# A change to a kernel

A Trainium2 kernel in Tile. Each change is traced through the code before it is run; then its result is given, and at the end why.

## The inputs

The reference program's inputs, by name, type and shape:

~~~text
x: float32 [8, 2048, 64]
adj: int32 [2048, 2048]
L0_gnn_W: float32 [64, 64]
L0_gnn_a: float32 [128, 1]
L0_gnn_node_weights: float32 [2048]
L0_gnn_node_bias: float32 [2048]
L0_gnn_ln_gamma: float32 [64]
L0_gnn_ln_beta: float32 [64]
L1_gnn_w0: float32 [1, 1]
L1_gnn_b0: float32 [1]
L1_gnn_wa: float32 [64]
L1_gnn_ba: float32 [64]
L2_gnn_W_self: float32 [64, 64]
L2_gnn_b_self: float32 [64]
L2_gnn_W_neigh: float32 [64, 64]
L2_gnn_b_neigh: float32 [64]
L2_gnn_ln_gamma: float32 [64]
L2_gnn_ln_beta: float32 [64]
L3_gnn_Wh: float32 [4, 64, 64]
L3_gnn_bh: float32 [4, 64]
L3_gnn_Wo: float32 [64, 256]
L3_gnn_bo: float32 [64]
L3_gnn_gamma: float32 [64]
L3_gnn_beta: float32 [64]
~~~

## The kernel

This version passes the check below. Parts that the changes do not touch are left out, as marked.

~~~python
from contextlib import ExitStack
import concourse.bass as bass
import concourse.tile as tile
from concourse import mybir
from concourse.masks import make_identity
from concourse._compat import with_exitstack
F32 = mybir.dt.float32
BF16 = mybir.dt.bfloat16
F16 = mybir.dt.float16
FP8 = mybir.dt.float8e4
I32 = mybir.dt.int32
U32 = mybir.dt.uint32
# ... lines 13 to 15 left out
PSUM = bass.MemoryType.PSUM
P = 128
# ... lines 18 to 24 left out
def kernel_body(ctx: ExitStack, tc: tile.TileContext, ins: dict, out: bass.AP):
    nc = tc.nc
    x, adj = ins["x"], ins["adj"]
    B, N, D = x.shape
    NT = N // P
    BD = B * D
    NP = B // 2
    CW = 512
    NCH = N // CW
    TPC = CW // P
    HN = ins["L3_gnn_Wh"].shape[0]
    GN = 64
    GB = 32
    NG = P // GN
    GS = 5
    GE = GS * P
    SL = 24
    WINDOWS = [(0, 20), (10, 32), (20, 44), (32, 54), (44, 64)]
    def blocks_of(s):
        a, b = WINDOWS[s]
        return [(k, max(a, k * GB), min(b, (k + 1) * GB)) for k in range(GN // GB) if a < (k + 1) * GB and b > k * GB]
    FIRST_OF = [min(s for s in range(GS) if any(x[0] == k for x in blocks_of(s))) for k in range(GN // GB)]
    LAST_OF = [max(s for s in range(GS) if any(x[0] == k for x in blocks_of(s))) for k in range(GN // GB)]
    TOGETHER = ((0, 3), (1, 4), (2,))
    QS = [(s, x[0]) for s in range(GS) for x in blocks_of(s)]
    NQ = len(QS)
    MID = GS // 2
    FROM = [QS.index((s, WINDOWS[s][0] // GB)) * GB + WINDOWS[s][0] % GB for s in range(GS)]
    def node_block(g, k):
        return slice(g * GN + k * GB, g * GN + (k + 1) * GB)
    const = ctx.enter_context(tc.tile_pool(name="const", bufs=1))
# ... lines 56 to 59 left out
    ones_col = const.tile([P, 1], F32, name="ones_col")
    nc.vector.memset(ones_col, 1.0)
    flag = const.tile([1, 1], I32, name="flag")
    def rows(name, src, pool):
        n = src.shape[0]
        t = pool.tile([P, n], F32, name=name)
        nc.sync.dma_start(t, src.unsqueeze(0).to_broadcast([P, n]))
        return t
    def over(v, shape):
        for _ in shape[1:-1]:
            v = v.unsqueeze(1)
        return v.to_broadcast(shape)
    def along(v):
        return v.unsqueeze(len(v.shape)).to_broadcast([*v.shape, D])
# ... lines 74 to 79 left out
    def transposed(dst, src, psp):
        pt = psp.tile([P, NP, P], F32, name="pt")
        for p in range(NP):
            nc.tensor.transpose(pt[:, p], src[:, 2 * p:2 * p + 2, :].rearrange("p b d -> p (b d)"), ident)
        nc.scalar.copy(dst, pt)
    fast = ExitStack()
    main = fast.enter_context(tc.tile_pool(name="main", bufs=1))
    small = fast.enter_context(tc.tile_pool(name="small", bufs=2))
    dram = fast.enter_context(tc.tile_pool(name="tables", bufs=1, space=bass.MemoryType.DRAM))
# ... lines 89 to 95 left out
        for _ in range(3):
# ... lines 97 to 99 left out
    def norm_stats(chunks):
        n = len(chunks)
        st = small.tile([P, n, NP, 6], F32, name=f"st{n}")
        for c, v in enumerate(chunks):
            for a in range(NP):
                nc.vector.bn_stats(st[:, c, a], v[:, 2 * a:2 * a + 2, :].rearrange("p b d -> p d b"))
        triples = st.rearrange("p n a (k m) -> p (n a k) m", m=3)
        var, rstd, tmp, nmr = (small.tile([P, n * B], F32, name=f"ln_{k}{n}") for k in "vrtm")
        nc.vector.scalar_tensor_tensor(var, triples[:, :, 2], 1.0 / D, eps.to_broadcast(var.shape),
                                       op0=ALU.mult, op1=ALU.add)
        inv_sqrt(rstd, var, tmp)
        nc.vector.scalar_tensor_tensor(nmr, triples[:, :, 1], -1.0, rstd, op0=ALU.mult, op1=ALU.mult)
        return rstd, nmr
    def normed(chunks, stats):
        rstd, nmr = stats
        for c, v in enumerate(chunks):
            for b in range(B):
                k = c * B + b
                nc.scalar.activation(v[:, b], v[:, b], AF.Identity, scale=rstd[:, k:k + 1], bias=nmr[:, k:k + 1])
# ... lines 119 to 124 left out
    X = main.tile([P, NT, B, D], F32, name="X")
# ... lines 126 to 132 left out
    Sel = main.tile([P, NT, NG, NQ, GB], FP8, name="Sel")
# ... lines 134 to 139 left out
    DENSE = 7
    ET = fast.enter_context(tc.tile_pool(name="matrix", bufs=1)).tile([P, NT, DENSE * P], FP8, name="ET")
    def gather(dst, table, it, s, g):
        nc.gpsimd.indirect_dma_start(
            out=dst, out_offset=None, in_=table[:, :],
            in_offset=bass.IndirectOffsetOnAxis(ap=src[:, it, s, g:g + 1], axis=0))
    E = D + 1
# ... lines 147 to 153 left out
    rtab = dram.tile([N + 1, 2 * BD], F32, name="rtab")
    no_row(htab0)
    no_row(rtab)
    l0 = ExitStack()
    wp = l0.enter_context(tc.tile_pool(name="l0w", bufs=1))
# ... lines 159 to 163 left out
    ap_ = adj_.enter_context(tc.tile_pool(name="adjp", bufs=2))
    aps = adj_.enter_context(tc.tile_pool(name="adjps", bufs=2, space=PSUM))
    def load(it):
        at = ap_.tile([P, N], I32, name="at", bufs=3)
# ... lines 168 to 205 left out
    HALF = 2
    def node_products(t0, wk, ps):
        var, rstd, tmp = (wk.tile([P, HALF, B], F32, name=f"h_{k}") for k in "vrt")
        pq = wk.tile([P, HALF, NP, 2, 2], F32, name="pq")
        held = []
# ... lines 211 to 249 left out
    before = aw.tile([P, P], F32, name="before")
    nc.gpsimd.iota(before, pattern=[[1, P]], base=0, channel_multiplier=-1, allow_small_or_imprecise_dtypes=True)
# ... lines 252 to 273 left out
    for it in range(NT):
        at = ats.pop(it) if it in ats else load(it)
        nc.scalar.dma_start(X[:, it], x[:, it * P:(it + 1) * P, :].rearrange("b p d -> p b d"))
        on = ap_.tile([P, N], BF16, name="on")
        nc.scalar.activation(on, at, AF.Sign, bias=minus_half, accum_out=deg[:, it:it + 1])
        key = ap_.tile([P, N], F16, name="key")
# ... lines 280 to 312 left out
        nc.scalar.activation(apart, node_half, AF.Abs, scale=2.0, bias=ends[:, it:it + 1])
        nc.vector.tensor_scalar(SelT[:, it], apart, deg[:, it:it + 1], None, op0=ALU.is_lt, saturate=False)
        pl = plist[:, 1:1 + GS * NG * (SL + 1)].rearrange("p (g l) -> p g l", l=SL + 1)
        ps = plist[:, CW // 2:CW // 2 + GE].rearrange("p (s n) -> p s n", n=P)
# ... lines 317 to 320 left out
        for k in range(GN // GB):
            of = [q for q, x in enumerate(QS) if x[1] == k]
            nc.scalar.activation(Sel[:, it, :, of[0]:of[-1] + 1].rearrange("p g q n -> p q g n"),
                                 ps.rearrange("p s (g k n) -> p s g k n", k=GN // GB, n=GB)[:, FIRST_OF[k]:LAST_OF[k] + 1, :, k],
                                 AF.Copy, saturate=False)
        at_ = ap_.tile([P, GS, NG], F32, name="at_")
        nc.vector.tensor_tensor(at_, place.unsqueeze(2).to_broadcast(at_.shape),
                                pl[:, :, SL].rearrange("p (s g) -> p s g", g=NG), ALU.subtract)
        hit = ap_.tile([P, GS * NG, SL], F32, name="hit")
        nc.vector.tensor_tensor(hit, node_no[:, 0:SL].unsqueeze(1).to_broadcast(hit.shape),
                                at_.rearrange("p s g -> p (s g)").unsqueeze(2).to_broadcast(hit.shape), ALU.subtract)
        nc.vector.scalar_tensor_tensor(hit, hit, 1.0, pl[:, :, 0:SL], op0=ALU.is_equal, op1=ALU.mult)
        nc.vector.tensor_reduce(at_.rearrange("p s g -> p (s g)"), hit, AX.X, ALU.add)
        nc.vector.tensor_scalar(at_, at_, float(N), None, op0=ALU.min)
        nc.vector.tensor_scalar(src[:, it], at_, -1.0, float(N), op0=ALU.mult, op1=ALU.add)
        if it % HALF == HALF - 1:
# ... lines 337 to 344 stand in the diff
    HB = B // 2
    w0 = rows("w0", ins["L1_gnn_w0"].rearrange("a b -> (a b)"), wp)
    bb = rows("bb", ins["L1_gnn_b0"], wp)
    wa = rows("wa", ins["L1_gnn_wa"], wp)
    nc.vector.tensor_scalar_mul(w0, w0, 0.7071067811865476)
# ... lines 350 to 358 left out
    def fetch(it):
# ... lines 360 to 371 left out
        held[it] = hs, pe
    def weights(it):
        hs, pe = held[it]
        wm = wk.tile([P, NG, GS, B], F32, name="wm")
        for g in range(NG):
            nc.vector.tensor_tensor(wm[:, g], pe[:, 0, g], hs[g][:, :, :, 0], ALU.add)
        nc.vector.scalar_tensor_tensor(wm, wm, 0.2, wm, op0=ALU.mult, op1=ALU.max)
        nc.scalar.activation(pe[:, 1], wm, AF.Exp)
    def weigh(it):
        hs, pe = held[it]
        po = ps_o.tile([P, 2, CW], F32, name="po")
        pv = po[:, :, 0:HB * E].rearrange("p j (b e) -> p j b e", e=E)
        for g in range(NG):
            W = wk.tile([P, NQ, B, GB], F32, name="W", bufs=3)
            for k in range(GN // GB):
                of = [q for q, x in enumerate(QS) if x[1] == k]
                ss = [QS[q][0] for q in of]
                shape = [P, len(of), B, GB]
                nc.vector.tensor_tensor(W[:, of[0]:of[-1] + 1], Sel[:, it, g, of[0]:of[-1] + 1].unsqueeze(2).to_broadcast(shape),
                                        pe[:, 1, g, ss[0]:ss[-1] + 1].unsqueeze(3).to_broadcast(shape), ALU.mult)
            for n in range(NQ // 2):
                for t in range(B):
                    j, b = divmod(t, HB)
                    for q in (n, n + NQ // 2):
                        s, k = QS[q]
                        nc.tensor.matmul(pv[node_block(g, k), j, b], W[:, q, t], hs[g][:, s, t, 1:], start=(n == 0 and b == 0),
                                         stop=(n == NQ // 2 - 1 and b == HB - 1))
# ... lines 399 to 406 stand in the diff
    def combine(it):
        po = held.pop(it)
        z = ps_w.tile([P, B, D], F32, name="z")
        nc.vector.tensor_tensor(z.rearrange("p (j b) d -> p j b d", j=2), po[:, :, :, 1:],
                                H[:, it, :, 2:].rearrange("p (j b) d -> p j b d", j=2), ALU.add)
        nc.vector.tensor_tensor(z, z, over(g0, z.shape), ALU.mult)
        nc.vector.tensor_tensor(z, z, over(b0, z.shape), ALU.add)
        e = ps_w.tile([P, B, D], F32, name="e")
        nc.scalar.activation(e, z, AF.Exp)
        zs[it] = z, e
    def activate(it):
        z, e = zs.pop(it)
        nc.vector.scalar_tensor_tensor(X[:, it], e, 1.0, X[:, it], op0=ALU.min, op1=ALU.add)
        nc.vector.scalar_tensor_tensor(X[:, it], z, 0.0, X[:, it], op0=ALU.max, op1=ALU.add)
        if it % 2:
            stats[it - 1] = stats[it] = norm_stats([X[:, it - 1], X[:, it]])
    fs, rs = {}, {}
# ... lines 424 to 435 stand in the diff
        nc.vector.tensor_tensor(e, fs[it].rearrange("p (h b) d -> p h b d", h=2), over(wa, e.shape), ALU.mult)
        nc.scalar.activation(r[:, :, 0], r[:, :, 1], AF.Exp)
    def row_out(it):
        r = rs.pop(it)
        nc.vector.tensor_tensor(r[:, :, 1], fs.pop(it).rearrange("p (h b) d -> p h (b d)", h=2), r[:, :, 0], ALU.mult)
        nc.sync.dma_start(rtab[it * P:(it + 1) * P, :], r.rearrange("p h a n -> p (h a n)"))
# ... lines 442 to 576 stand in the diff
    RD = 2 * HN * NP
    recT = f3w.tile([RD, P], F32, name="recT")
    few = f3w.tile([RD, NT], F32, name="few")
    early = ExitStack()
# ... lines 581 to 588 left out
    mean_row = f3w.tile([P, P], F32, name="mean_row")
    nc.vector.memset(mean_row, 1.0 / (B * P))
    shift = f3w.tile([P, 1], F32, name="shift")
# ... lines 592 to 601 left out
        xTs[it] = hp.tile([P, NP * P], F32, name="xT", bufs=2)
# ... lines 603 to 637 left out
    def set_shifts():
        pm = misc([P, HN])
        nc.tensor.matmul(pm, mean_row, self_sc, start=True, stop=True)
        nc.vector.tensor_scalar(self_sc, pm, -1.0, LEVEL, op0=ALU.mult, op1=ALU.add)
        for h in range(HN):
# ... lines 643 to 695 stand in the diff
        sums, rss, selfs, shown = {}, {}, {}, []
        def newton(st):
            n = st.shape[1]
            triples = st.rearrange("p n a (k m) -> p (n a k) m", m=3)
            var, rstd, tmp, nmr = (small.tile([P, 4 * B], F32, name=f"l2_{k}", bufs=4)[:, 0:n * B] for k in "vrtm")
            nc.vector.scalar_tensor_tensor(var, triples[:, :, 2], 1.0 / D, eps.to_broadcast(var.shape), op0=ALU.mult, op1=ALU.add)
            inv_sqrt(rstd, var, tmp)
            nc.vector.scalar_tensor_tensor(nmr, triples[:, :, 1], -1.0, rstd, op0=ALU.mult, op1=ALU.mult)
            return rstd, nmr
        def take_stats(st, k, v):
            for a in range(NP):
                nc.vector.bn_stats(st[:, k, a], v[:, 2 * a:2 * a + 2, :].rearrange("p b d -> p d b"))
        def scaled(to, v, stats, k, b):
            rstd, nmr = stats
            own = slice(k * B + b, k * B + b + 1)
            nc.scalar.activation(to[:, b], v[:, b], AF.Identity, scale=rstd[:, own], bias=nmr[:, own])
        def both(v, stats, k, b, on_dve):
            rstd, nmr = stats
            for i, b_ in enumerate((b, b + 1, b + B // 2, b + B // 2 + 1)):
                own = slice(k * B + b_, k * B + b_ + 1)
                if i < 4 - on_dve:
                    scaled(v, v, stats, k, b_)
                else:
                    nc.vector.tensor_scalar(v[:, b_], v[:, b_], rstd[:, own], nmr[:, own], op0=ALU.mult, op1=ALU.add)
# ... lines 720 to 722 left out
        def chain(ts, st, left):
            stats = newton(st)
            for _ in range(WAIT if left else 0):
                yield False
# ... lines 727 to 740 stand in the diff
                engine = nc.gpsimd if by_pool else nc.vector
                engine.tensor_tensor(z, z, over(g2, [P, B, D]), ALU.mult)
                engine.tensor_tensor(X[:, t], z, X[:, t], ALU.add)
                if not by_pool:
                    take_stats(st, k, X[:, t])
            if left < 2:
                take_stats(st, 0, X[:, ts[0]])
            stats = newton(st)
            for _ in range(WAIT if left else 0):
                yield False
            for k, t in enumerate(ts):
                for b in range(0, B // 2, 2):
                    both(X[:, t], stats, k, b, 1 if left < 3 else 0)
# ... lines 754 to 757 left out
            show(ts[-1])
        def show(t):
            Xo = ones_x[len(shown) % len(ones_x)]
            shown.append(t)
            nc.gpsimd.tensor_copy(Xo[:, :, 1:], X[:, t, :, 1:])
            nc.sync.dma_start(xtab[t * P:(t + 1) * P, 0:BD // 2], Xo[:, 0:B // 2].rearrange("p b d -> p (b d)"))
            pair_of = xtab[t * P:(t + 1) * P, BD // 2:].rearrange("n (a k d) -> n a k d", k=2, d=D)
            for k_ in range(2):
                nc.sync.dma_start(pair_of[:, :, 1 - k_], Xo[:, B // 2 + k_::2])
        def advance():
            for c in list(chains):
                busy = next(c, None)
                if busy is None:
                    chains.remove(c)
# ... lines 772 to 784 stand in the diff
                together.pop()
                chains.append(chain(ts, st, len(sizes)))
        by_list = list(range(NT - 1, DENSE - 1, -1))
        quads = [(it, c) for it in by_list for c in range(len(TOGETHER))]
        def selection(n):
            if n < len(by_list):
                it = by_list[n]
                selfs[it] = wk.tile([P, NG, NQ, GB], F32, name="self_", bufs=3)
                nc.scalar.activation(selfs[it], Sel[:, it], AF.Copy)
        def fetch(n):
            if n < len(quads):
                it, c = quads[n]
                rss[n] = {}
                for s in TOGETHER[c]:
                    for g in range(NG):
                        rss[n][s, g] = gk.tile([P, BD], F32, name="rs")
                        gather(rss[n][s, g], ytab, it, s, g)
        def add_edges(n):
            it, c = quads[n]
            if c == 0:
                selection(by_list.index(it) + 2)
                sums[it] = pa.tile([P, BD], F32, name="pa")
            for (s, g), rs in rss[n].items():
                for k, _, _ in blocks_of(s):
                    nodes = node_block(g, k)
                    nc.tensor.matmul(sums[it][nodes], selfs[it][:, g, QS.index((s, k))], rs, start=(c == 0), stop=(c == len(TOGETHER) - 1))
            if c == len(TOGETHER) - 1:
                finish(it)
        beside = {**{2 + 4 * h: (prepare, h) for h in range(HN)}, 64: (turn_nodes, 0),
                  **{72 + 8 * h: (own_scores, h) for h in range(HN)}, 104: (set_shifts,)}
        steps = [(it, jt) for it in range(DENSE) for jt in range(NT)]
        LATE, EARLY = 18, 10
        engines = {mybir.EngineType.PE, mybir.EngineType.Activation, mybir.EngineType.DVE, mybir.EngineType.Pool}
        with tc.manual_schedule(engines=engines):
            fetch(0)
            fetch(1)
            selection(0)
            selection(1)
            n = 0
            for k, (it, jt) in enumerate(steps):
# ... lines 825 to 831 stand in the diff
                if k in beside:
                    f, *a = beside[k]
                    f(*a)
                for _ in range(2 if k % 2 == 0 else 1):
                    advance()
                while n < len(quads) and n * (len(steps) - LATE - EARLY) <= (k - LATE) * len(quads):
                    add_edges(n)
                    fetch(n + 2)
                    n += 1
            while chains:
                advance()
    ptab = dram.tile([N, 3 * BD], BF16, name="ptab")
# ... lines 844 to 850 left out
    with early, ExitStack() as heads:
        wk = heads.enter_context(tc.tile_pool(name="f3s", bufs=2))
        gk = heads.enter_context(tc.tile_pool(name="f3g", bufs=11))
        ps_t = heads.enter_context(tc.tile_pool(name="f3pst", bufs=1, space=PSUM))
        ps_s = heads.enter_context(tc.tile_pool(name="f3pss", bufs=2, space=PSUM))
        ps_o = heads.enter_context(tc.tile_pool(name="f3pso", bufs=2, space=PSUM))
# ... lines 857 to 862 left out
        def quarters(W, v, hs):
            pq = ps_s.tile([P, 2, 2, 2, P], F32, name="pscore")
            for n, h in enumerate(hs):
                for k in range(2):
                    own = slice(k * D, (k + 1) * D)
# ... lines 868 to 879 left out
        TURN = (0, 2, 1, 4, 3)
        steps = [(it, g, s) for it in range(NT) for g in range(NG) for s in TURN]
        OPEN, CLOSE = (0, 2), (1, 3)
        def fetch(k):
            it, g, s = steps[k]
            xss[k] = gk.tile([P, BD], F32, name="xs")
            gather(xss[k], xtab, it, s, g)
# ... lines 887 to 908 left out
        def back(k):
            it, g, s = steps[k]
            xs, w = xss.pop(k), ws.pop(k)
            for blk, a, b in blocks_of(s):
                if s == OPEN[blk]:
                    pos[it, g, blk] = ps_o.tile([P, NP, HN, GB], F32, name="po")
                po = pos[it, g, blk]
# ... lines 916 to 933 left out
        def invert(it):
# ... lines 935 to 940 left out
            R = Rs[it] = wk.tile([P, HN, 2, 2, P], F32, name="R", bufs=1)
# ... lines 942 to 946 left out
        def last_invert(it):
# ... lines 948 to 955 left out
            rec = last_recs.rearrange("p h (a k) -> p h a k", k=2)
# ... lines 957 to 965 left out
        def divide(it, h0):
            z = zs[it, h0].rearrange("p j h a n -> p j h (a n)")
            nc.vector.tensor_tensor(z, z, Rs[it][:, h0:h0 + 2].rearrange("p h j a n -> p j h (a n)"), ALU.mult)
        def wo_all(it):
            ph = ps_s.tile([P, 2, CW], F32, name="pscore")
            for h in range(HN):
                z = zs[it, h - h % 2]
                for k in range(2):
                    own = slice(k * D, (k + 1) * D)
# ... lines 975 to 997 left out
        def wo_products(it, h, pool=None):
# ... lines 999 to 1003 left out
        def add_head(it, h, ph):
# ... lines 1005 to 1010 left out
            else:
                so_far = h2s[it]
                h2 = h2s[it] = wk.tile([P, B, D], F32, name="h2")
                HB = B // 2
# ... lines 1015 to 1026 left out
        def pieces(it, eng=nc.gpsimd):
            h2f = h2s[it].rearrange("p b d -> p (b d)")
            hp3 = wk.tile([P, 3, BD], BF16, name="hp3")
            rest = wk.tile([P, BD], F32, name="rest", bufs=1)
            nc.scalar.copy(hp3[:, 0], h2f)
            nc.vector.tensor_tensor(rest, h2f, hp3[:, 0], ALU.subtract)
            nc.scalar.copy(hp3[:, 1], rest)
            eng.tensor_tensor(hp3[:, 2], rest, hp3[:, 1], ALU.subtract)
            nc.sync.dma_start(ptab[it * P:(it + 1) * P, :], hp3.rearrange("p k n -> p (k n)"))
            eng.tensor_tensor(X[:, it], X[:, it], over(b3, [P, B, D]), ALU.add)
# ... lines 1037 to 1039 left out
        def make_bar():
# ... lines 1041 to 1046 left out
            for g in range(NG):
                own = slice(g * GN, (g + 1) * GN)
                for k in range(GN // GB):
                    nc.vector.tensor_copy(bar[own, g, k], not_own[own, k * GB:(k + 1) * GB].unsqueeze(1).to_broadcast([GN, B, GB]))
        def node_side(it, pool, **kw):
            hi = pool.tile([P, 3, BD], BF16, name="hi")
# ... lines 1053 to 1067 left out
        engines = {mybir.EngineType.PE, mybir.EngineType.Activation, mybir.EngineType.DVE, mybir.EngineType.Pool}
        AHEAD = 7
        with tc.manual_schedule(engines=engines):
# ... lines 1071 to 1109 left out
    with ExitStack() as fifth:
        fp = fifth.enter_context(tc.tile_pool(name="f5w", bufs=1))
        gk = fifth.enter_context(tc.tile_pool(name="f5g", bufs=9))
# ... lines 1113 to 1115 left out
        ps_e = fifth.enter_context(tc.tile_pool(name="f5pse", bufs=1, space=PSUM))
        ps_o = fifth.enter_context(tc.tile_pool(name="f5pso", bufs=1, space=PSUM))
        g3 = rows("g3", ins["L3_gnn_gamma"], fp)
        for it in range(2):
# ... lines 1120 to 1125 left out
        hss, hsTs, pes, ws, wxs, zs, stats, sums = ({} for _ in range(8))
        def fetch(u):
            it, s = units[u]
            hs = hss[u] = gk.tile([P, NG, B, E], F32, name="hs")
            for g in range(NG):
                gather(hs[:, g].rearrange("p b e -> p (b e)"), ktab, it, s, g)
# ... lines 1132 to 1192 left out
                sums[it] = ps_o.tile([P, 2, CW], F32, name="po")
# ... lines 1194 to 1210 left out
        def divide(it):
            po = sums.pop(it)[:, :, 0:B // 2 * E].rearrange("p j (a e) -> p j a e", e=2 * E)
            rd = recs[:, it].rearrange("p (j a k) -> p j a k", j=2, a=2)
            for k in range(2):
                nc.vector.reciprocal(rd[:, :, :, k], po[:, :, :, k * (2 * E - 1)])
            z = zs[it] = fk.tile([P, B, D], F32, name="z", bufs=6)
            z4 = z.rearrange("p (j a k) d -> p j a k d", j=2, a=2)
            po = po[:, :, :, 1:1 + P].rearrange("p j a (k d) -> p j a k d", d=D)
            nc.vector.tensor_tensor(z4[:, 0], po[:, 0], along(rd[:, 0]), ALU.mult)
            for k in range(2):
                nc.vector.tensor_tensor(z4[:, 1, :, 1 - k], po[:, 1, :, k], along(rd[:, 1, :, k]), ALU.mult)
            leaky(it)
        def leaky(it):
            nc.vector.scalar_tensor_tensor(zs[it], zs[it], 0.2, zs[it], op0=ALU.mult, op1=ALU.max)
        PAIRED = NT - 2
        triples = {}
        def take_stats(it):
            t0 = it - it % 2 if it < PAIRED else it
            if it == t0:
                triples[t0] = small.tile([P, 2 if it < PAIRED else 1, NP, 6], F32, name=f"st{2 if it < PAIRED else 1}")
            for a in range(NP):
                nc.vector.bn_stats(triples[t0][:, it - t0, a], zs[it][:, 2 * a:2 * a + 2, :].rearrange("p b d -> p d b"))
# ... lines 1233 to 1240 left out
        def normalise(it, b0=0, b1=B):
            t0 = it - it % 2 if it < PAIRED else it
            rstd, nmr = stats[t0]
            for b in range(b0, b1):
                c = (it - t0) * B + b
                v, r, n = zs[it][:, b], rstd[:, c:c + 1], nmr[:, c:c + 1]
                if b % 2 and it >= PAIRED:
                    nc.vector.tensor_scalar(v, v, r, n, op0=ALU.mult, op1=ALU.add)
                else:
                    nc.scalar.activation(v, v, AF.Identity, scale=r, bias=n)
# ... lines 1251 to 1289 left out
        FIRST, TURNED, SCORED = range(3)
# ... lines 1291 to 1317 left out
        with tc.manual_schedule(engines=engines):
# ... lines 1319 to 1343 left out
        nc.tensor.matmul(pb, ones_col, nbad, start=True, stop=True)
# ... lines 1345 to 1349 left out
    with tc.If(bad > 0), ExitStack() as anyway:
        main = anyway.enter_context(tc.tile_pool(name="gmain", bufs=1))
        small = anyway.enter_context(tc.tile_pool(name="gsmall", bufs=2))
# ... lines 1353 to 1360 left out
        X = main.tile([P, NT, B, D], F32, name="X")
# ... lines 1362 to 1367 left out
        r_deg = main.tile([P, NT], F32, name="r_deg")
# ... lines 1369 to 1371 left out
        with tc.tile_pool(name="adjp", bufs=3) as ap_, tc.tile_pool(name="adjps", bufs=4, space=PSUM) as aps:
            for it in range(NT):
                at = ap_.tile([P, N], I32, name="at")
# ... lines 1375 to 1388 left out
                own = ap_.tile([P, P], F32, name="own")
# ... lines 1390 to 1427 left out
            wk = l0.enter_context(tc.tile_pool(name="l0k", bufs=5))
# ... lines 1429 to 1514 left out
                        rec = wk.tile([D, CW], F32, name="rec", tag="t2")
# ... lines 1516 to 1538 left out
            wp = l1.enter_context(tc.tile_pool(name="l1w", bufs=1))
            wk = l1.enter_context(tc.tile_pool(name="l1k", bufs=2))
            ps = l1.enter_context(tc.tile_pool(name="l1ps", bufs=3, space=PSUM))
            pa = l1.enter_context(tc.tile_pool(name="l1pa", bufs=4, space=PSUM))
# ... lines 1543 to 1548 left out
            R = wp.tile([P, NT, 2, 2, HB * D], F32, name="R")
            pc = [pa.tile([1, HB * D], F32, name="pa") for _ in range(2)]
# ... lines 1551 to 1590 left out
                    po = pa.tile([P, 2, HB * D], F32, name="pa")
# ... lines 1592 to 1597 left out
                    rec = wk.tile([P, HB * D], F32, name="rec")
# ... lines 1599 to 1604 left out
            wp = l2.enter_context(tc.tile_pool(name="l2w", bufs=1))
            wk = l2.enter_context(tc.tile_pool(name="l2k", bufs=2))
            ps = l2.enter_context(tc.tile_pool(name="l2ps", bufs=2, space=PSUM))
            pa = l2.enter_context(tc.tile_pool(name="l2pa", bufs=4, space=PSUM))
            Wsn = wp.tile([P, 2, P], F32, name="Wsn")
# ... lines 1610 to 1617 left out
            S = wp.tile([P, NT, B, D], F32, name="S")
            Y = wp.tile([P, NT, BD], F32, name="Y")
            for t in range(NT):
                xT = wk.tile([P, NP, P], F32, name="xT")
                transposed(xT, X[:, t], ps)
                for g in range(NP // 2):
                    py = pa.tile([P, 2, 2, P], F32, name="pa")
# ... lines 1625 to 1634 left out
                po = pa.tile([P, BD], F32, name="pa")
# ... lines 1636 to 1687 left out
            bias = wp.tile([D, HN + 1], F32, name="bias")
# ... lines 1689 to 1706 left out
                    xT = wp.tile([P, N], F32, name="xT")
# ... lines 1708 to 1721 left out
                            nc.tensor.matmul(ph[:, q], state["xT"][k * D:(k + 1) * D, ts],
                                             WhT[k * D:(k + 1) * D, h * D:(h + 1) * D], start=True, stop=True)
# ... lines 1724 to 1742 left out
                        pa = ps_a.tile([P, CW], F32, name="pa")
# ... lines 1744 to 1760 left out
                    po = ps_o.tile([P, CW], F32, name="po")
# ... lines 1762 to 1768 left out
                    rec = wk.tile([D, CW], F32, name="rec", bufs=1)
# ... lines 1770 to 1823 left out
~~~

## The check

Each version is built for the chip and then run in the instruction-level simulator with its race detector on. The run must end, and the outputs must be finite and agree with the reference within bounds. A version can fail by a data race, a semaphore race, a deadlock, NaN or inf, wrong values, a read of memory that it has not written, or a refusal by the build. The simulator fills memory that was never written with NaN and refuses most reads of bytes that still belong to an earlier tile. Tile gives a tile its slot at its first write; tiles of one tag take their slots in the order in which the code first writes them, while other ready work may be reordered; a deadlock over slots is found when the kernel is built.

## Change 1, to the kernel above

~~~diff
--- before.py
+++ after.py
@@ -337,8 +337,9 @@
             node_products(it - HALF + 1, ap_, aps)
     adj_.close()
     rk = l0.enter_context(tc.tile_pool(name="l0r", bufs=4))
-    wk = l0.enter_context(tc.tile_pool(name="l0k", bufs=2))
-    ps_e = l0.enter_context(tc.tile_pool(name="l0pse", bufs=2, space=PSUM))
+    l0k = ExitStack()
+    wk = l0k.enter_context(tc.tile_pool(name="l0k", bufs=2))
+    ps_e = l0k.enter_context(tc.tile_pool(name="l0pse", bufs=2, space=PSUM, side="right"))
     ps_o = l0.enter_context(tc.tile_pool(name="l0pso", bufs=2, space=PSUM))
     ps_w = l0.enter_context(tc.tile_pool(name="l0psw", bufs=1, space=PSUM))
     held, zs, stats = {}, {}, {}
@@ -399,8 +400,11 @@
         held[it] = pv
     def divide(it):
         po = held[it]
-        rd = wk.tile([P, 2, HB], F32, name="rd")
+        rd = rk.tile([P, 2, HB], F32, name="rd", bufs=2)
         nc.vector.reciprocal(rd, po[:, :, :, 0])
+        if it == NT - 1:
+            nc.vector.tensor_tensor(po[:, :, :, 1:], po[:, :, :, 1:], along(rd), ALU.mult)
+            return
         for t in range(B):
             j, b = divmod(t, HB)
             nc.scalar.activation(po[:, j, b, 1:], po[:, j, b, 1:], AF.Copy, scale=rd[:, j, b:b + 1])
@@ -424,12 +428,20 @@
     def normalise(it):
         rstd, nmr = stats.pop(it)
         own = slice(it % 2 * B, it % 2 * B + B)
-        normed([X[:, it]], (rstd[:, own], nmr[:, own]))
+        if it < NT - 2:
+            normed([X[:, it]], (rstd[:, own], nmr[:, own]))
+        else:
+            for b in range(B):
+                v, c = X[:, it, b], it % 2 * B + b
+                if b % 2:
+                    nc.scalar.activation(v, v, AF.Identity, scale=rstd[:, c:c + 1], bias=nmr[:, c:c + 1])
+                else:
+                    nc.vector.tensor_scalar(v, v, rstd[:, c:c + 1], nmr[:, c:c + 1], op0=ALU.mult, op1=ALU.add)
         f = fs[it] = rk.tile([P, B, D], F32, name="f")
         nc.scalar.activation(f, X[:, it], AF.Exp, scale=w0, bias=bb)
-        if it % 2:
-            for t in (it - 1, it):
-                nc.scalar.activation(fs[t], fs[t], AF.Ln, bias=ones_col)
+    def soften(t0):
+        for t in (t0, t0 + 1):
+            nc.scalar.activation(fs[t], fs[t], AF.Ln, bias=ones_col)
     def logits(it):
         r = rs[it] = rk.tile([P, 2, 2, HB * D], F32, name="r")
         e = r[:, :, 1].rearrange("p h (b d) -> p h b d", d=D)
@@ -442,135 +454,254 @@
     engines = {mybir.EngineType.PE, mybir.EngineType.Activation, mybir.EngineType.DVE, mybir.EngineType.Pool}
     with tc.manual_schedule(engines=engines):
         fetch(0)
-        for k in range(NT + 5):
+        for k in range(NT):
             if k + 1 < NT:
                 fetch(k + 1)
-            if k < NT:
-                weights(k)
-            if 1 <= k <= NT:
+            weights(k)
+            if k == NT - 1:
+                weigh(k)
+            if k >= 1:
                 divide(k - 1)
-            if 2 <= k <= NT + 1:
+            if k >= 2:
                 combine(k - 2)
-            if k < NT:
+            if k < NT - 1:
                 weigh(k)
-            if 2 <= k <= NT + 1:
+            if k >= 2:
                 activate(k - 2)
-            if 3 <= k <= NT + 2:
+            if k >= 3:
                 normalise(k - 3)
+                if k % 2 == 0:
+                    soften(k - 4)
             if k % 2 and k >= 5:
                 logits(k - 5)
                 logits(k - 4)
             if k % 2 == 0 and k >= 6:
                 row_out(k - 6)
                 row_out(k - 5)
+    l0k.close()
+    r_stack, l1 = ExitStack(), ExitStack()
+    ra = r_stack.enter_context(tc.tile_pool(name="l1ra", bufs=1, side="right", reuse_waits="tile"))
+    slots = [l1.enter_context(tc.tile_pool(name="l1pa0", bufs=2, space=PSUM, side="right", reuse_waits="tile"))]
+    first_slot = slots[0]
+    R, rfs, sums = {}, {}, {}
+    SOON, FIRST = 5, 3
+    def rows_tile(jt, pool):
+        R[jt] = pool.tile([P, 3, 2, 2, HB * D], BF16, name=f"R{jt}")
+    def load_rows(jt):
+        if jt < NT:
+            rfs[jt] = ra.tile([P, 2 * BD], F32, name="rf", bufs=2)
+            nc.sync.dma_start(rfs[jt], rtab[jt * P:(jt + 1) * P, :])
+    def pieces(jt):
+        if jt < NT:
+            rf = rfs.pop(jt)
+            hi, mid, lo = (R[jt][:, q].rearrange("p h a n -> p (h a n)") for q in range(3))
+            if jt < SOON:
+                nc.gpsimd.tensor_copy(hi, rf)
+                nc.gpsimd.tensor_tensor(rf, rf, hi, ALU.subtract)
+                nc.gpsimd.tensor_copy(mid, rf)
+                nc.gpsimd.tensor_tensor(lo, rf, mid, ALU.subtract)
+                return
+            nc.scalar.copy(hi, rf)
+            nc.vector.tensor_tensor(rf, rf, hi, ALU.subtract)
+            nc.scalar.copy(mid, rf)
+            nc.vector.tensor_tensor(lo, rf, mid, ALU.subtract)
+    def new_sums():
+        pool = slots.pop(0)
+        return pool, [pool.tile([P, 2, HB * D], F32, name="pa") for _ in range(2)]
+    def add_rows(it, jt):
+        if jt == 0:
+            sums[it] = new_sums()
+        po = sums[it][1]
+        for q in range(3):
+            for h in range(2):
+                nc.tensor.matmul(po[h].rearrange("p a f -> p (a f)"), ET[:, jt, it * P:(it + 1) * P],
+                                 R[jt][:, q, h].rearrange("p a f -> p (a f)"),
+                                 start=(jt == 0 and q == 0), stop=(jt == NT - 1 and q == 2))
+    for jt in range(11):
+        rows_tile(jt, ra)
+    with tc.manual_schedule(engines=engines):
+        load_rows(0)
+        load_rows(1)
+        row_out(NT - 6)
+        row_out(NT - 5)
+        for t in range(SOON):
+            pieces(t)
+            load_rows(t + 2)
+            add_rows(0, t)
+        combine(NT - 2)
+        divide(NT - 1)
+        activate(NT - 2)
+        normalise(NT - 3)
+        soften(NT - 4)
+        combine(NT - 1)
+        activate(NT - 1)
+        logits(NT - 4)
+        logits(NT - 3)
+        normalise(NT - 2)
+        normalise(NT - 1)
+        row_out(NT - 4)
+        row_out(NT - 3)
+        soften(NT - 2)
+        for t in (NT - 2, NT - 1):
+            logits(t)
+        for t in (NT - 2, NT - 1):
+            row_out(t)
     l0.close()
-    with ExitStack() as l1:
-        wp = l1.enter_context(tc.tile_pool(name="l1w", bufs=1))
-        wk = l1.enter_context(tc.tile_pool(name="l1k", bufs=2))
-        gk = l1.enter_context(tc.tile_pool(name="l1g", bufs=6))
-        pa = l1.enter_context(tc.tile_pool(name="l1pa", bufs=8, space=PSUM))
-        R = {jt: wp.tile([P, 3, 2, 2, HB * D], BF16, name=f"R{jt}") for jt in reversed(range(NT))}
-        rfs = {}
-        def load_rows(jt):
-            if jt < NT:
-                rfs[jt] = wk.tile([P, 2 * BD], F32, name="rf")
-                nc.sync.dma_start(rfs[jt], rtab[jt * P:(jt + 1) * P, :])
-        def pieces(jt):
-            if jt < NT:
-                rf = rfs.pop(jt)
-                hi, mid, lo = (R[jt][:, q].rearrange("p h a n -> p (h a n)") for q in range(3))
-                nc.scalar.copy(hi, rf)
-                nc.vector.tensor_tensor(rf, rf, hi, ALU.subtract)
-                nc.scalar.copy(mid, rf)
-                nc.vector.tensor_tensor(lo, rf, mid, ALU.subtract)
-        def new_sums():
-            return [pa.tile([P, 2, HB * D], F32, name="pa") for _ in range(2)]
-        def add_rows(po, it, jt):
-            for q in range(3):
-                for h in range(2):
-                    nc.tensor.matmul(po[h].rearrange("p a f -> p (a f)"), ET[:, jt, it * P:(it + 1) * P],
-                                     R[jt][:, q, h].rearrange("p a f -> p (a f)"),
-                                     start=(jt == 0 and q == 0), stop=(jt == NT - 1 and q == 2))
-        done, later, stats = set(), {}, {}
-        def at_step(k, f, *a):
-            later.setdefault(k, []).append((f, a))
-        def finish(it, k):
-            po = sums.pop(it)
-            for h in range(2):
-                rec = wk.tile([P, HB * D], F32, name="rec")
-                nc.vector.reciprocal(rec, po[h][:, 0])
-                nc.vector.tensor_tensor(po[h][:, 1], po[h][:, 1], rec, ALU.mult)
-                Xs = X[:, it, h * HB:(h + 1) * HB, :].rearrange("p b d -> p (b d)")
-                nc.vector.tensor_tensor(Xs, po[h][:, 1], Xs, ALU.add)
-            done.add(it)
-            if it ^ 1 in done:
-                at_step(k + 2, take_stats, it & ~1)
-                at_step(k + 6, scale, it & ~1)
-        def take_stats(t0):
-            stats[t0] = norm_stats([X[:, t0], X[:, t0 + 1]])
-        def scale(t0):
-            normed([X[:, t0], X[:, t0 + 1]], stats.pop(t0))
-        FIRST = 3
-        sums = {}
-        quads = [(it, c) for it in range(NT - 1, DENSE - 1, -1) for c in range(len(TOGETHER))]
-        rss, selfs = {}, {}
-        def fetch(n):
-            if n < len(quads):
-                it, c = quads[n]
-                rss[n] = {}
-                for s in TOGETHER[c]:
-                    for g in range(NG):
-                        rss[n][s, g] = gk.tile([P, 2, BD], F32, name="rs")
-                        gather(rss[n][s, g].rearrange("p h n -> p (h n)"), rtab, it, s, g)
-        def add_edges(n):
+    rb = r_stack.enter_context(tc.tile_pool(name="l1rb", bufs=1, side="right", reuse_waits="tile"))
+    for jt in range(11, NT):
+        rows_tile(jt, rb)
+    gk = l1.enter_context(tc.tile_pool(name="l1g", bufs=6, reuse_waits="tile"))
+    wk = l1.enter_context(tc.tile_pool(name="l1k", bufs=2, reuse_waits="tile"))
+    slots.append(l1.enter_context(tc.tile_pool(name="l1pa1", bufs=2, space=PSUM, reuse_waits="tile")))
+    last_slots = list(slots[-1:])
+    more = ExitStack()
+    slots += [more.enter_context(tc.tile_pool(name=f"l1pa{k}", bufs=2, space=PSUM, reuse_waits="tile")) for k in (2, 3)]
+    done, later, stats, normal = set(), [], {}, []
+    rss, selfs = {}, {}
+    by_list = list(range(NT - 1, DENSE - 1, -1))
+    quads = [(it, c) for it in by_list for c in range(len(TOGETHER))]
+    def finish(it):
+        pool, po = sums.pop(it)
+        for h in range(2):
+            rec = wk.tile([P, HB * D], F32, name="rec")
+            nc.vector.reciprocal(rec, po[h][:, 0])
+            nc.vector.tensor_tensor(po[h][:, 1], po[h][:, 1], rec, ALU.mult)
+            Xs = X[:, it, h * HB:(h + 1) * HB, :].rearrange("p b d -> p (b d)")
+            nc.vector.tensor_tensor(Xs, po[h][:, 1], Xs, ALU.add)
+        slots.append(pool)
+        done.add(it)
+        if it ^ 1 in done:
+            later.extend([None, (take_stats, it & ~1), None, None, None, (scale, it & ~1)])
+    def take_stats(t0):
+        stats[t0] = norm_stats([X[:, t0], X[:, t0 + 1]])
+    def scale(t0):
+        normed([X[:, t0], X[:, t0 + 1]], stats.pop(t0))
+        normal.extend([t0, t0 + 1])
+    def due():
+        while later:
+            x = later.pop(0)
+            if x is None:
+                return
+            x[0](*x[1:])
+    def selection(n):
+        if n < len(by_list):
+            it = by_list[n]
+            selfs[it] = wk.tile([P, NG, NQ, GB], F32, name="self_", bufs=3)
+            nc.scalar.activation(selfs[it], Sel[:, it], AF.Copy)
+    def fetch(n):
+        if n < len(quads):
             it, c = quads[n]
-            if c == 0:
-                selfs[it] = wk.tile([P, NG, NQ, GB], F32, name="self_")
-                nc.scalar.activation(selfs[it], Sel[:, it], AF.Copy)
-                sums[it] = new_sums()
-            for h in range(2):
-                for (s, g), rs in rss[n].items():
-                    for k, _, _ in blocks_of(s):
-                        nodes = node_block(g, k)
-                        nc.tensor.matmul(sums[it][h][nodes].rearrange("p a f -> p (a f)"), selfs[it][:, g, QS.index((s, k))],
-                                         rs[:, h], start=(c == 0), stop=(c == len(TOGETHER) - 1))
-        steps = [(it, jt) for jt in range(NT) for it in range(FIRST)] + [(it, jt) for it in range(FIRST, DENSE) for jt in range(NT)]
-        LATE, EARLY = 9, 4
-        engines = {mybir.EngineType.PE, mybir.EngineType.Activation, mybir.EngineType.DVE, mybir.EngineType.Pool}
-        with tc.manual_schedule(engines=engines):
-            load_rows(0)
-            load_rows(1)
-            fetch(0)
-            fetch(1)
-            pieces(0)
-            load_rows(2)
-            pieces(1)
-            load_rows(3)
-            n = 0
-            for k, (it, jt) in enumerate(steps):
-                if k % FIRST == 0 and k < NT * FIRST:
-                    pieces(jt + 2)
-                    load_rows(jt + 4)
-                if jt == 0:
-                    sums[it] = new_sums()
-                add_rows(sums[it], it, jt)
-                if jt == NT - 1:
-                    finish(it, k)
-                while n < len(quads) and n * (len(steps) - LATE - EARLY) <= (k - LATE) * len(quads):
-                    add_edges(n)
-                    if quads[n][1] == len(TOGETHER) - 1:
-                        finish(quads[n][0], k)
-                    fetch(n + 2)
-                    n += 1
-                for f, a in later.pop(k, ()):
-                    f(*a)
-            for k in sorted(later):
-                for f, a in later[k]:
-                    f(*a)
+            rss[n] = {}
+            for s in TOGETHER[c]:
+                for g in range(NG):
+                    rss[n][s, g] = gk.tile([P, 2, BD], F32, name="rs")
+                    gather(rss[n][s, g].rearrange("p h n -> p (h n)"), rtab, it, s, g)
+    def add_edges(n):
+        it, c = quads[n]
+        if c == 0:
+            selection(by_list.index(it) + 2)
+            sums[it] = new_sums()
+        for h in range(2):
+            for (s, g), rs in rss[n].items():
+                for k, _, _ in blocks_of(s):
+                    nodes = node_block(g, k)
+                    nc.tensor.matmul(sums[it][1][h][nodes].rearrange("p a f -> p (a f)"), selfs[it][:, g, QS.index((s, k))],
+                                     rs[:, h], start=(c == 0), stop=(c == len(TOGETHER) - 1))
+        if c == len(TOGETHER) - 1:
+            finish(it)
+        fetch(n + 2)
+    steps = [(it, jt) for jt in range(SOON) for it in range(1, FIRST)] + \
+            [(it, jt) for jt in range(SOON, NT) for it in range(FIRST)] + [(it, jt) for it in range(FIRST, DENSE) for jt in range(NT)]
+    AMID, LATE = 18, 14
+    n = 0
+    with tc.manual_schedule(engines=engines):
+        fetch(0)
+        fetch(1)
+        pieces(SOON)
+        load_rows(SOON + 2)
+        selection(0)
+        selection(1)
+        made = SOON + 1
+        for k, (it, jt) in enumerate(steps):
+            if made < NT and (k % 3 == 2 or jt + 2 >= made):
+                pieces(made)
+                load_rows(made + 2)
+                made += 1
+            add_rows(it, jt)
+            if jt == NT - 1:
+                finish(it)
+            due()
+            if k >= LATE and n < AMID and (k - LATE) * AMID >= n * (len(steps) - LATE):
+                add_edges(n)
+                n += 1
+    more.close()
+    r_stack.close()
+    slots[:] = [first_slot, *last_slots]
+    l2y = ExitStack()
+    wp = l2y.enter_context(tc.tile_pool(name="l2w", bufs=1, side="right", reuse_waits="tile"))
+    turned = ExitStack()
+    tk = turned.enter_context(tc.tile_pool(name="l2t", bufs=2, side="right", reuse_waits="tile"))
+    ps = turned.enter_context(tc.tile_pool(name="l2ps", bufs=2, space=PSUM, reuse_waits="tile"))
+    pa = turned.enter_context(tc.tile_pool(name="l2py", bufs=1, space=PSUM, reuse_waits="tile"))
     xtab = dram.tile([N + 1, BD], F32, name="xtab")
     ytab = dram.tile([N + 1, BD], F32, name="ytab")
     no_row(xtab)
     no_row(ytab)
+    Wsn = wp.tile([P, 2, P], F32, name="Wsn")
+    nc.gpsimd.memset(Wsn, 0.0)
+    for k, w in enumerate(("L2_gnn_W_self", "L2_gnn_W_neigh")):
+        nc.sync.dma_start(Wsn[0:D, k, 0:D], ins[w])
+        nc.sync.dma_start(Wsn[D:P, k, D:P], ins[w])
+    bsn = rows("bs", ins["L2_gnn_b_self"], wp)
+    bn = rows("bn", ins["L2_gnn_b_neigh"], wp)
+    nc.vector.tensor_tensor(bsn, bsn, bn, ALU.add)
+    g2 = rows("g2", ins["L2_gnn_ln_gamma"], wp)
+    b2 = rows("b2", ins["L2_gnn_ln_beta"], wp)
+    S = [wp.tile([P, B, D], F32, name=f"S{t}") for t in range(NT)]
+    Y = [wp.tile([P, 3, NP, P], BF16, name=f"Y{t}") for t in range(NT)]
+    xts = {}
+    def turn_x(t):
+        xts[t] = tk.tile([P, NP, P], F32, name="xT")
+        transposed(xts[t], X[:, t], ps)
+    def products(t):
+        xT = xts.pop(t)
+        py = pa.tile([P, NP, 2, P], F32, name="py")
+        for p in range(NP):
+            nc.tensor.matmul(py[:, p].rearrange("p a n -> p (a n)"), xT[:, p],
+                             Wsn.rearrange("p a n -> p (a n)"), start=True, stop=True)
+        hi, mid, lo = (Y[t][:, k] for k in range(3))
+        y = tk.tile([P, NP, P], F32, name="y", bufs=3)
+        nc.scalar.copy(y, py[:, :, 1])
+        nc.sync.dma_start(ytab[t * P:(t + 1) * P, :], y.rearrange("p a n -> p (a n)"))
+        nc.gpsimd.tensor_copy(hi, y)
+        nc.vector.tensor_tensor(S[t].rearrange("p (q b) d -> p q b d", b=2), py[:, :, 0].rearrange("p q (b d) -> p q b d", d=D),
+                                over(bsn, [P, NP, 2, D]), ALU.add)
+        rest = tk.tile([P, NP, P], F32, name="rest", bufs=3)
+        nc.vector.tensor_tensor(rest, py[:, :, 1], hi, ALU.subtract)
+        nc.scalar.copy(mid, rest)
+        nc.gpsimd.tensor_tensor(lo, rest, mid, ALU.subtract)
+        nc.vector.tensor_tensor(X[:, t], X[:, t], over(b2, [P, B, D]), ALU.add)
+    with tc.manual_schedule(engines=engines):
+        shown, count = [], 0
+        while count < NT:
+            if n < len(quads):
+                add_edges(n)
+                n += 1
+            due()
+            due()
+            if n == len(quads) and not normal and len(shown) == count:
+                while later and not normal:
+                    due()
+            for _ in range(1 if n % 2 else 2):
+                if normal:
+                    t = normal.pop(0)
+                    turn_x(t)
+                    shown.append(t)
+                if count < len(shown) - 1 or (count < len(shown) and not normal):
+                    products(shown[count])
+                    count += 1
+    turned.close()
+    l1.close()
     f3w = fast.enter_context(tc.tile_pool(name="f3w", bufs=1))
     recs = f3w.tile([P, NT, B], F32, name="recs")
     last_recs = f3w.tile([P, HN, B], F32, name="last_recs")
@@ -643,53 +774,14 @@
             for k in range(2):
                 row = slice(k * D, k * D + 1)
                 nc.vector.tensor_copy(G[row, h, row], self_sc[row, h:h + 1])
-    with ExitStack() as l2:
-        wp = l2.enter_context(tc.tile_pool(name="l2w", bufs=1))
+    with l2y, ExitStack() as l2:
         wk = l2.enter_context(tc.tile_pool(name="l2k", bufs=2))
         ps_m = l2.enter_context(tc.tile_pool(name="l2pm", bufs=2, space=PSUM))
-        Wsn = wp.tile([P, 2, P], F32, name="Wsn")
-        nc.gpsimd.memset(Wsn, 0.0)
-        for k, w in enumerate(("L2_gnn_W_self", "L2_gnn_W_neigh")):
-            nc.sync.dma_start(Wsn[0:D, k, 0:D], ins[w])
-            nc.sync.dma_start(Wsn[D:P, k, D:P], ins[w])
-        bsn = rows("bs", ins["L2_gnn_b_self"], wp)
-        bn = rows("bn", ins["L2_gnn_b_neigh"], wp)
-        nc.vector.tensor_tensor(bsn, bsn, bn, ALU.add)
-        g2 = rows("g2", ins["L2_gnn_ln_gamma"], wp)
-        b2 = rows("b2", ins["L2_gnn_ln_beta"], wp)
         for h in range(HN):
             load_weights(h)
-        r_deg = wp.tile([P, NT], F32, name="r_deg")
+        r_deg = f3w.tile([P, NT], F32, name="r_deg")
         nc.vector.tensor_scalar(r_deg, deg, 1.0, None, op0=ALU.max)
         nc.vector.reciprocal(r_deg, r_deg)
-        S = wp.tile([P, NT, B, D], F32, name="S")
-        Y = wp.tile([P, NT, 3, NP, P], BF16, name="Y")
-        by_matrix, by_list = list(range(DENSE)), list(range(NT - 1, DENSE - 1, -1))
-        turns = by_matrix[:3] + [t for k in range(0, NT - DENSE, 2) for t in by_list[k:k + 2] + by_matrix[k + 3:k + 5]]
-        turns = sorted(range(NT), key=lambda t: turns.index(t) if t in turns else NT)
-        with ExitStack() as turned:
-            tk = turned.enter_context(tc.tile_pool(name="l2t", bufs=2))
-            ps = turned.enter_context(tc.tile_pool(name="l2ps", bufs=2, space=PSUM))
-            pa = turned.enter_context(tc.tile_pool(name="l2py", bufs=2, space=PSUM))
-            for t in turns:
-                xT = tk.tile([P, NP, P], F32, name="xT")
-                transposed(xT, X[:, t], ps)
-                py = pa.tile([P, NP, 2, P], F32, name="py")
-                for p in range(NP):
-                    nc.tensor.matmul(py[:, p].rearrange("p a n -> p (a n)"), xT[:, p],
-                                     Wsn.rearrange("p a n -> p (a n)"), start=True, stop=True)
-                hi, mid, lo = (Y[:, t, k] for k in range(3))
-                y = tk.tile([P, NP, P], F32, name="y", bufs=3)
-                nc.scalar.copy(y, py[:, :, 1])
-                nc.sync.dma_start(ytab[t * P:(t + 1) * P, :], y.rearrange("p a n -> p (a n)"))
-                nc.gpsimd.tensor_copy(hi, y)
-                nc.vector.tensor_tensor(S[:, t].rearrange("p (q b) d -> p q b d", b=2), py[:, :, 0].rearrange("p q (b d) -> p q b d", d=D),
-                                        over(bsn, [P, NP, 2, D]), ALU.add)
-                rest = tk.tile([P, NP, P], F32, name="rest", bufs=3)
-                nc.vector.tensor_tensor(rest, py[:, :, 1], hi, ALU.subtract)
-                nc.scalar.copy(mid, rest)
-                nc.gpsimd.tensor_tensor(lo, rest, mid, ALU.subtract)
-                nc.vector.tensor_tensor(X[:, t], X[:, t], over(b2, [P, B, D]), ALU.add)
         gk = l2.enter_context(tc.tile_pool(name="l2g", bufs=8))
         pa = l2.enter_context(tc.tile_pool(name="l2pa", bufs=4, space=PSUM))
         pz = l2.enter_context(tc.tile_pool(name="l2pz", bufs=2, space=PSUM))
@@ -727,14 +819,14 @@
             st = small.tile([P, 4, NP, 6], F32, name="l2_sx")[:, 0:len(ts)]
             for k, t in enumerate(ts):
                 if left < 2:
-                    z = S[:, t]
+                    z = S[t]
                     for b in range(0, B // 2, 2):
                         both(z, stats, k, b, 1)
                         yield True
                 else:
                     z = pz.tile([P, B, D], F32, name="z")
                     for b in range(B):
-                        scaled(z, S[:, t], stats, k, b)
+                        scaled(z, S[t], stats, k, b)
                         if b % 2:
                             yield True
                 by_pool = left < 2 and k == 0
@@ -772,13 +864,13 @@
                 elif busy:
                     return
         def finish(it):
-            sf = S[:, it].rearrange("p b d -> p (b d)")
+            sf = S[it].rearrange("p b d -> p (b d)")
             nc.vector.scalar_tensor_tensor(sf, sums.pop(it), r_deg[:, it:it + 1], sf, op0=ALU.mult, op1=ALU.add)
             nc.vector.tensor_scalar(sf, sf, 0.0, None, op0=ALU.max)
             if not together:
                 together.append((small.tile([P, 4, NP, 6], F32, name="l2_st")[:, 0:sizes[0]], []))
             st, ts = together[0]
-            take_stats(st, len(ts), S[:, it])
+            take_stats(st, len(ts), S[it])
             ts.append(it)
             if len(ts) == sizes[0]:
                 sizes.pop(0)
@@ -825,7 +917,7 @@
                 if jt == 0:
                     sums[it] = pa.tile([P, BD], F32, name="pa")
                 for q in range(3):
-                    nc.tensor.matmul(sums[it], ET[:, jt, it * P:(it + 1) * P], Y[:, jt, q].rearrange("p a n -> p (a n)"),
+                    nc.tensor.matmul(sums[it], ET[:, jt, it * P:(it + 1) * P], Y[jt][:, q].rearrange("p a n -> p (a n)"),
                                      start=(jt == 0 and q == 0), stop=(jt == NT - 1 and q == 2))
                 if jt == NT - 1:
                     finish(it)
~~~

### Trace

1. Hunks in order.
   - Hunk 1: `wk` and `ps_e` move to an `l0k` stack, with `ps_e` on the right side of PSUM.
   - Hunk 2: `rd` moves to `rk` (bufs=2), and the last tile is divided on DVE.
   - Hunk 3: `normalise` splits the last two tiles between ACT and DVE, and the Ln becomes `soften`.
   - Hunk 4: the loop stops at NT, with its tail run beside the first `add_rows`. Sums come from a `slots` list of two-bank pools. R is split over `ra`/`rb`. `turn_x` and `products` of layer 2 run beside the last edge quads.
   - Hunk 5: the old layer 2 preparation goes, and `r_deg` moves to `f3w`.
   - Hunks 6 to 8: `S[t]` and `Y[t]` become lists.

2. Sizes. `pt` is [P, NP, P] filled from pairs of D, so D=64. The old `pa` with bufs=8 fills PSUM with [P, 2, HB*D], one bank each at B=8. `beside` reaches 104 inside `DENSE * NT` steps, and `rows_tile` splits at 11, so NT=16 fits; it is used below. Then `by_list` is 15..7, nine tiles, 27 quads.

3. Tail of layer 0. The loop's last trip k=15 runs `divide(14)`, `combine(13)`, `activate(13)`, `normalise(12)`, `logits(10)`, `logits(11)`. `row_out` has done 0..9. The tail runs `row_out(10)`, `row_out(11)`, `combine(14)`, `divide(15)`, `normalise(13)`, `soften(12)`, and so on to 15. Each tile gets each stage once and in order. Tag `f` has four slots: `normalise(15)` needs f(11) freed by `row_out(11)`, which is earlier. Closed.

4. Does `weigh(15)` before `combine(13)` jam `ps_o`? po(15) needs po(13), freed by `combine(13)` on DVE. DVE's entries before it are the W products of 15 and the reciprocal of po(14). W has three slots, freed by the matmuls of 13 and 14, which precede on PE. DVE therefore reaches `combine(13)` while PE waits. No cycle.

5. The new divide is `nc.vector.tensor_tensor(po[:, :, :, 1:], po[:, :, :, 1:], along(rd), ALU.mult)`. It has one PSUM input, `rd` in SBUF and fp32 output. The Trainium skill's PSUM page allows one PSUM tensor input and 4-byte writes for VectorE. The DVE half of `normalise` uses [P,1] fp32 scalars on SBUF data, which is legal.

6. PSUM banks. While layer 0 ends, `ps_o` holds 4, `ps_w` 2 and `l1pa0` 2: eight. After `l0.close()`, `l1pa1`..`l1pa3` take the six. After `more.close()`, `l2ps` takes 2 and `l2py` 2 (4 KiB, bufs=1), beside four for the two kept pools: eight again.

7. Does `slots.pop(0)` ever find an empty list? Tile 0 takes pa0, then tiles 1 and 2 take pa1 and pa2, and the edges take pa3. Steps number 10+33+64=107. Edge n runs at k=14+ceil(93n/18), so n=17 runs at k=102 and AMID is reached. Tiles 0, 1, 2 finish at k=40, 41, 42 before tile 3 opens at 43. At most four are open, and none at `more.close()`. Closed.

8. SBUF on the right. R and `rf` take 16*6144+8192=106496 bytes. Their successors take 16*(2048+3072)=81920 for S and Y, 16384 for `l2t` and a few KiB of weights, which is less. What stands on the left beside `ra` is left out, so that total cannot be formed.

9. Gathers. `gk` is `bufs=6`. A quad has 4, 4 or 2 `rs` tiles for c=0, 1, 2. `add_edges(n)` ends with `fetch(n + 2)`. For n with c=2, quad n+1 still holds 4 and n+2 wants 4: eight over six slots. The last two gathers must wait for matmuls of `add_edges(n + 1)`. Pool is in the `engines` of the manual schedule, and the Trainium skill's PSUM page calls GpSimdE's queue strict FIFO, so later Pool work waits behind them. In the 107 steps nothing on Pool is needed meanwhile, because `pieces` from 5 on uses ACT and DVE. Harmless there.

10. Is Pool needed meanwhile in the last loop? `products` has `nc.gpsimd.tensor_copy(hi, y)`, then `nc.vector.tensor_tensor(rest, py[:, :, 1], hi, ALU.subtract)`. So `py` is freed only after Pool's `hi`, and `py` has one slot. Two `products` between such a fetch and the next `add_edges` would make PE wait on Pool. The trips must be counted.

11. `normal` at entry. Pairs complete at k=40 (14), 41 (0), 58 (2), 71 (12), 90 (4) and 102 (10). A pair's `scale` runs at the fifth `due`, so all but that of 10 are done: `normal` = 14,15,0,1,2,3,12,13,4,5, with `scale(10)` pending. The first `due` of the loop adds 10 and 11: twelve tiles.

12. Trips, with n after its increment.
   - Trip 1: n=19, one pass, turns 14, no products.
   - Trip 2: n=20, two passes, shown 3, count 2.
   - Trip 3: `add_edges(20)` is c=2 and blocks the last two gathers of quad 22. n=21, one pass, one `products`, count 3. Its `py` is free from trip 2, and PE then reaches `add_edges(21)`, whose `rs` and `selfs` are ready. It passes.
   - Trip 4: n=22, two passes, count 5.
   - Trip 5: n=23, one pass, count 6, shown 7.
   - Trip 6: `add_edges(23)` is c=2 and calls `fetch(25)`. Quad 24 holds four `rs`, so the third and fourth gathers of 25 wait for `add_edges(24)`. n=24 gives `range(2)`. `normal` still holds 13,4,5,10,11, so both passes run `products`: `products(12)`, then `products(13)`.

13. Following trip 6. `products(12)` fills `py` on PE, and ACT copies `y`. Pool's `hi` for 12 stands behind the third gather of quad 25. DVE's `rest` for 12 waits for `hi`, so `py` stays held. PE's matmuls of `products(13)` need that single `py` slot and wait. `add_edges(24)` is written in trip 7, after them on PE, and only its matmuls free `rs` of quad 24. The ring is gather(25) → `add_edges(24)` → `products(13)` → `rest(12)` → `hi(12)` → gather(25).

14. Could another `rs` slot be free? `fetch(24)` came with quad 23 (2) live: 4+2=6. After `add_edges(23)` only 24's four remain, so two are free and the third gather has none. Could PE skip ahead? PE is listed in the manual schedule, and the skill's TensorE page keeps MATMULs in program order. The ring stands.

15. Remaining places. `r_deg`, `S[t]` and `Y[t]` are written before use under their new names. `self_` for tiles 9, 8 and 7 is selected two tiles ahead, so ACT is not in the ring.

16. Forecast: the slot ring of `rs` and `py` in trip 6 does not depend on timing and should be found when the kernel is built. The unseen SBUF total is only a possibility, ranked below it. A deadlock is expected.

Verdict before the run: it deadlocks (chance of passing: 10 in 100).

### Result

The version deadlocked.

~~~text
DeadlockException: Deadlock detected!
Tile rs_6996 (needed by I-6999, InstDMACopy from kernel.py::143) is waiting for a slot of tag 'rs' (without tag= or offset=, a tile's tag is its name) of pool 'l1g' (bufs=6); all of that tag's slots are held by rs_6934, rs_6938, rs_6942, rs_6946, rs_6988, rs_6992.
Tile py_7058 (needed by I-7059, InstMatmult from kernel.py::670) is waiting for a slot of tag 'py' (without tag= or offset=, a tile's tag is its name) of pool 'l2py' (bufs=1); all of that tag's slots are held by py_7036.
If the tiles on a line above must be live at the same time, raise bufs= for their tag or give some of them another tag.
[cut]
~~~

## Trying a fix

Step 13 found it: rs_6996 is the third gather of quad 25, rs_6934 to rs_6946 are quad 24, and py_7036 blocks py_7058. One `products` must stand between a c=2 fetch and the next `add_edges`; pacing supplies this without SBUF or PSUM.

~~~diff
--- before.py
+++ after.py
@@ -693,5 +693,5 @@
                 while later and not normal:
                     due()
-            for _ in range(1 if n % 2 else 2):
+            for _ in range(1 if n % 3 == 0 else 2):
                 if normal:
                     t = normal.pop(0)
~~~

Fetches overflow six slots only after c=2 quads, where the incremented `n` is 21 or 24. Each such trip now runs one `products`; its `py` is free beforehand, so PE reaches the next `add_edges` and frees `rs`. Other fetches fit: 4+2 or 2+4. Counts still reach 16, with one pass per trip once `n` is 27. The deadlock should go; hidden SBUF totals or a race in later pool reuse remain the main risk. Chance of passing: 70 in 100.

The patched version passed the check.

The run confirms that the new pacing removes the deadlock and that the space suffices; the patched version was not run on a chip. It cures the fault, giving up the second pass beside `add_edges(23)`. "only after c=2 quads, where the incremented `n` is 21 or 24" holds in the last loop; the 107 steps overflow too, at every third `n` from 3 to 18, and so does `fetch(1)` before them, with 4+4. "must stand" means at most one. `fetch(n + 2)` still over-requests there.

## Why change 1 failed

The code's slot counts give the rule: a gather may block its queue only if no work behind it is needed, on any engine, before the matmuls that free its slot. The earlier kernel had the same `fetch(n + 2)`, but its printed lines show no Pool compute in that loop: the work that is now `products` ran later, in the `turns` loop, with `py` at bufs=2.

On a chip. The build stops while the instructions are being ordered, so no program exists and nothing reaches a chip.

The trace in hindsight. The forecast was right, by the right cause. Steps 9 to 14 decided it.

Two steps hold a false sentence, without effect. Step 4, "DVE's entries before it are the W products of 15 and the reciprocal of po(14)", leaves out `weights(15)`, whose two adds and one `scalar_tensor_tensor` also precede `combine(13)` on DVE. Step 11, "A pair's `scale` runs at the fifth `due`", fails for pair 0: its entries in `later` queue behind those of pair 14, so its `scale` runs at the ninth; `normal` at entry is the same.

The sizes in step 2 (NT=16) were a guess from indices. Step 8 left the SBUF total open; the failing build stops over slots, and the patched version, with the same pools, shows the space suffices.

To carry over. When Pool or another engine in a manual schedule both issues gathers into a rotating tag and does work that another queue needs, check that each gather's slot is freed by an instruction written before it, counting unequal group sizes such as 4, 4, 2 against `bufs`. Where it is not, check that the freeing instruction does not wait, directly or through the order of any queue, for that engine's work behind the gather.
